# A change to a kernel

A Trainium2 kernel in raw Bass. Each change is traced through the code before it is run; then its result is given, and at the end why.

## The inputs

From the reference program:

~~~python
kernel_name = 'mk_gnn_ffn_d1_gnn_r8_1d9767'
~~~

The reference program's inputs, by name, type and shape:

~~~text
x: float32 [1250, 768]
src: int32 [40000]
dst: int32 [40000]
L0_gnn_W1: float32 [768, 768]
L0_gnn_a_src1: float32 [8, 96]
L0_gnn_a_dst1: float32 [8, 96]
L0_gnn_b1: float32 [768]
L0_gnn_W2: float32 [768, 768]
L0_gnn_a_src2: float32 [1, 768]
L0_gnn_a_dst2: float32 [1, 768]
L0_gnn_b2: float32 [768]
L0_ffn_phi: float32 [64, 16, 768]
L0_ffn_ln_g: float32 [64, 768]
L0_ffn_ln_b: float32 [64, 768]
L0_ffn_w1: float32 [64, 768, 1536]
L0_ffn_b1: float32 [64, 1536]
L0_ffn_w2: float32 [64, 1536, 768]
L0_ffn_b2: float32 [64, 768]
~~~

## The kernel

This version passes the check below. Parts that the changes do not touch are left out, as marked.

~~~python
from contextlib import ExitStack
import concourse.bass as bass
from concourse import mybir
from concourse.alu_op_type import AluOpType as ALU
F32 = mybir.dt.float32
BF16 = mybir.dt.bfloat16
F16 = mybir.dt.float16
U16 = mybir.dt.uint16
I32 = mybir.dt.int32
ACT = mybir.ActivationFunctionType
AX_X = mybir.AxisListType.X
RMAX = bass.bass_isa.ReduceOp.max
NODES = 1250
NP = 125
NT = NODES // NP
D = 768
KD = D // 128
HALF = D // 2
HEADS = 8
HC = D // HEADS
EDGES = 40000
NGROUP = 40
ECH = EDGES // NGROUP // NP
WIN = 50
NWIN = NODES // WIN
SLOPE = 0.2
NO_EDGE = -1e30
MAX_FLOOR = -1e20
EPS_LN = 1e-5
EPS_PHI = 1e-6
EPS_Z = 1e-16
NEXP = 64
PSLOT = 16
SLOTS = NEXP * PSLOT
ST = SLOTS // 128
GE = NEXP // ST
HID = 2 * D
KH = HID // 128
RING = 12
RW = HID
class Chain:
    def __init__(self, eng, sem):
        self.eng, self.sem, self.n, self.base, self.turn = eng, sem, 0, 0, 0
    def step(self, ins):
        ins.then_inc(self.sem, 1)
        self.n += 1
        self.eng.wait_ge(self.sem, self.turn + self.base + self.n)
    def enter(self, i, per):
        self.start, self.per, self.turn = self.n, per, i * per
    def leave(self, count):
        assert self.n - self.start == self.per, (self.n - self.start, self.per)
        self.n, self.turn = self.start, 0
        if isinstance(count, int):
            self.n += count * self.per
        else:
            self.base = count * self.per
def gnn_ffn(nc, x, src, dst, W1, a_src1, a_dst1, b1, W2, a_src2, a_dst2, b2,
            phi, ln_g, ln_b, w1, fb1, w2, fb2, out):
    with ExitStack() as ctx:
        WORDS = 53200
        arena = ctx.enter_context(nc.sbuf_tensor("arena", [128, WORDS], F32))
        ps = ctx.enter_context(nc.psum_tensor("ps", [128, 8, 512], F32))
        def sem(name):
            return ctx.enter_context(nc.semaphore(name))
        def at(off, *shape, parts=128, dtype=F32):
            n = 1
            for s in shape:
                n *= s
            size = 2 if dtype in (BF16, F16, U16) else 4
            words = (n * size + 3) // 4
            assert off + words <= WORDS, (off, words)
            v = arena[0:parts, off:off + words]
            if dtype != F32:
                v = v.bitcast(dtype)
            v = v[:, 0:n]
            if len(shape) == 2:
                v = v.rearrange("p (a b) -> p a b", b=shape[1])
            elif len(shape) == 3:
                v = v.rearrange("p (a b c) -> p a b c", b=shape[1], c=shape[2])
            elif len(shape) == 4:
                v = v.rearrange("p (a b c d) -> p a b c d", b=shape[1], c=shape[2], d=shape[3])
            return v
        H1 = at(0, NT, HEADS, HC + 1, parts=NP)
        CNT_OFF = 7760
        CNT3 = at(CNT_OFF, NT, NODES + WIN, parts=NP, dtype=U16)
        ALS_OFF = CNT_OFF + 6500
        ALS = at(ALS_OFF, HEADS, NODES, parts=NP)
        ALS2 = at(ALS_OFF + 6200, NODES, parts=NP)
        E_OFF = ALS_OFF + 10000
        X = at(E_OFF, NT, D, parts=NP)
        H2 = at(E_OFF, NT, D + 1, parts=NP)
        F_OFF = E_OFF + 7690
        NEGC = at(F_OFF, NODES, parts=NP, dtype=BF16)
        NEGS = at(F_OFF + 625, NT, NODES, parts=NP, dtype=BF16)
        neg_dram = nc.dram_tensor("neg_dram", (NT, NP, NODES), BF16, kind="Internal").ap()
        G_OFF = F_OFF + 6875
        W1A = at(G_OFF, KD, 2, HALF + 8)
        W2A = at(G_OFF, KD, 2, HALF + 1)
        WK = G_OFF + 4704
        TR = [at(WK + 1250 * r, NODES, parts=NP) for r in range(4)]
        TS = [at(F_OFF + 1875 + 1250 * r, NODES, parts=NP) for r in range(2)]
        PR = [at(WK + 5000, NT, NP, parts=NP), at(F_OFF + 4375, NT, NP, parts=NP)]
# ... lines 103 to 105 left out
        SM = WK + 8536
        IDENT = at(SM, 128)
        ALD = at(SM + 128, NT, HEADS, parts=NP)
        ALD2 = at(SM + 208, NT, parts=NP)
        M0 = at(SM + 218, HEADS, parts=NP)
        TN = at(SM + 226, HEADS, parts=NP)
        NM = at(SM + 234, HEADS, parts=NP)
        NL = at(SM + 320, HEADS, parts=NP)
        ALU8 = at(SM + 328, NT, HEADS, parts=NP)
        ALU8B = at(SM + 408, NT, parts=NP)
        RZ = at(SM + 242, HEADS, parts=NP)
        ALSN = [at(SM + 250 + 8 * s, HEADS, parts=NP) for s in range(2)]
        MV = at(SM + 266, NT, 2, parts=NP)
# ... lines 119 to 121 left out
        STD = at(SM + 286, NT, parts=NP)
        RSTD = at(SM + 296, NT, parts=NP)
        XH = [at(WK + 768 * s, D, parts=NP) for s in range(2)]
        XT = [at(WK + 1536 + 750 * s, KD, NP) for s in range(2)]
        AVEC = [at(WK + 3036 + 768 * s, 2, HALF) for s in range(2)]
        BST = at(WK + 4600, NT, 2, 6, parts=NP)
        SRCI = at(F_OFF, NGROUP, ECH, parts=NP, dtype=I32)
        DSTI = at(F_OFF + 320, NGROUP, ECH, parts=NP, dtype=I32)
        SRCF = at(F_OFF + 640, NGROUP * ECH, parts=NP)
        DSTF = at(F_OFF + 960, NGROUP, ECH, parts=NP)
        TA = at(F_OFF + 1280, NGROUP * ECH, parts=NP)
        KEYB = at(F_OFF + 1600, NGROUP * ECH, parts=NP)
        KEYA = at(F_OFF + 1920, NGROUP, ECH, parts=NP)
        KEY = at(F_OFF + 2240, NGROUP, ECH, parts=NP)
        TD = at(F_OFF + 2560, NGROUP, ECH, parts=NP)
        MK = at(F_OFF + 2880, NGROUP, ECH, parts=NP)
        GST = at(F_OFF + 3200, 2, NGROUP, parts=NP)
        GAR = at(F_OFF + 3280, 2, NGROUP, parts=NP)
        SPAN = at(F_OFF + 3360, NGROUP, parts=NP)
        FLG = at(F_OFF + 3400, 2, parts=NP)
        D0 = at(F_OFF + 3404, NGROUP, parts=NP)
        D0I = at(F_OFF + 3444, NGROUP, parts=NP, dtype=I32)
        WPI = at(F_OFF + 3484, 1, parts=NP, dtype=I32)
        IOI = at(F_OFF + 3500, NT * WIN, parts=NP, dtype=I32)
        IOB = at(F_OFF + 4000, 128, parts=NP, dtype=F16)
        IOK = at(F_OFF + 4064, NT * WIN, parts=NP, dtype=F16)
        OHR = 4
        OB = [at(F_OFF + 4320 + 64 * r, 128, parts=NP, dtype=F16) for r in range(OHR)]
        OK = [at(F_OFF + 4576 + 250 * r, NT * WIN, parts=NP, dtype=F16) for r in range(OHR)]
        CF = [at(WK + 1250 * r, NT, NP, parts=NP) for r in range(2)]
        AW = [at(768 * r, 2, HALF) for r in range(2)]
        AW2 = [at(WK + 6250, 2, HALF), at(WK + 5000, 2, HALF)]
        EL = at(WK + 5000, D, parts=NP)
        PHR = at(ALS_OFF, ST, D)
        B2R = at(WK + 7768, D, parts=NP)
        X2 = at(0, NT, D, parts=NP)
        CT_OFF = 7760
        CT = at(CT_OFF, ST, NODES)
        XH2_OFF = CT_OFF + 10000
        XH2 = at(XH2_OFF, NT, D + 1, parts=NP)
        L_OFF = XH2_OFF + 7690
        L = at(L_OFF, NT, SLOTS, parts=NP)
        PHT_OFF = L_OFF + 10240
        PHT = at(PHT_OFF, KD, SLOTS)
        XGT = at(PHT_OFF, KD, SLOTS)
        CM_OFF = PHT_OFF + 6144
        CMB = at(CM_OFF, SLOTS, parts=NP)
        PRE_OFF = CM_OFF + 1024
        GT = at(PRE_OFF, KD, NEXP)
        BT = at(PRE_OFF + 384, KD, NEXP)
        FB2T = at(PRE_OFF + 768, KD, NEXP)
        FB1T = at(PRE_OFF + 1152, KH, NEXP)
        FW = PRE_OFF + 1920
        XC = [at(FW + 768 * s, D, parts=NP) for s in range(2)]
        XCT = [at(FW + 1536 + 750 * s, KD, NP) for s in range(2)]
        XSW = at(FW, D)
        LC = [at(FW + 3040, SLOTS, parts=NP), at(FW + 5988, SLOTS, parts=NP)]
        CC = [at(FW + 4064, SLOTS, parts=NP), at(CM_OFF, SLOTS, parts=NP)]
        DIAG = at(FW + 3040, ST, 128)
        DC = [at(FW + 1536, NT, 128, parts=NP), at(FW + 2816, NT, 128, parts=NP)]
        SM2 = FW + 5088
        assert SM2 + 900 + SLOTS <= SM, (SM2, SM)
        CMX = at(SM2, ST, NT)
        CMN = at(SM2 + 80, ST)
        ONES = at(SM2 + 230, 128)
        NRM = at(SM2 + 360, KD, PSLOT)
        NRR = at(SM2 + 456, KD, PSLOT)
        RM = [at(SM2 + 580 + s, 1, parts=NP) for s in range(2)]
        RS = [at(SM2 + 582 + s, 1, parts=NP) for s in range(2)]
        RI = [at(SM2 + 584 + s, 1, parts=NP) for s in range(2)]
        CSI = at(SM2 + 555, 1)
        SST = at(SM2 + 556, 2, 6)
        SMV = at(SM2 + 568, 2)
        SSD = at(SM2 + 570, 1)
        SRD = at(SM2 + 571, 1)
        SQ = [at(FW, SLOTS), at(FW + 1024, SLOTS)]
        LDP = [at(FW + 2048, D, parts=NEXP), at(FW + 2816, D, parts=NEXP), at(FW + 3584, D, parts=NEXP)]
        LDB = at(L_OFF, HID, parts=NEXP)
        ring_off = [XH2_OFF + RW * s for s in range(11)] + [FW + 2816]
        RG = [at(o, RW) for o in ring_off]
        EW = FW
        CTC = at(EW, NODES)
        YT = at(EW + 1250, KD, 128)
        YS = at(EW + 2018, D)
        HB = at(EW + 4360, KH, PSLOT)
        HT = at(EW + 4552, KH, PSLOT)
        assert EW + 4744 <= SM
        L1_STEPS = 2 * HEADS + 7
        def PST(k, n, bank):
            v = ps[:, bank:min(bank + 3, 8), :].rearrange("p a (b n) -> p (a b) n", n=128)
            return v[:, k:k + n, 0:NP]
        def PSW(bank, n, width=128):
            return ps[:, bank:bank + 2, :].rearrange("p a (b n) -> p (a b) n", n=128)[:, 0:n, 0:width]
        x_in = sem("x_in"); w1_in = sem("w1_in"); avec_in = sem("avec_in"); edges_in = sem("edges_in")
# ... lines 216 to 246 left out
        w_in = [sem(f"w_in{s}") for s in range(RING)]
        w_used = sem("w_used"); hb_ready = sem("hb_ready"); h_ready = sem("h_ready")
        yT_ready = sem("yT_ready"); y_psum = sem("y_psum"); y_ready = sem("y_ready"); ctc_ready = sem("ctc_ready")
        part_psum = sem("part_psum"); part_added = sem("part_added"); out_done = sem("out_done")
# ... lines 251 to 253 left out
        def _(sp):
            for v, a in ((SRCI, src), (DSTI, dst)):
                sp.dma_start(v, a.rearrange("(g p j) -> p g j", p=NP, j=ECH)).then_inc(edges_in, 16)
            for v, a in zip(AVEC, (a_src1, a_dst1)):
                sp.dma_start(v.rearrange("p f c -> p (f c)"), a.rearrange("h c -> (h c)")[None, :].to_broadcast([128, D])).then_inc(avec_in, 16)
            for k in range(KD):
                sp.dma_start(W1A[:, k, :, 0:HALF], W1[128 * k:128 * k + 128, :].rearrange("p (f c) -> p f c", f=2)).then_inc(w1_in, 16)
            for i in range(NT):
                sp.dma_start(X[:, i, :], x[NP * i:NP * i + NP, :]).then_inc(x_in, 16)
            sp.dma_start(B1R, b1[None, :].to_broadcast([NP, D])).then_inc(b1row_in, 16)
            sp.wait_ge(h1_psum, NT)
            for k in range(KD):
                sp.dma_start(W2A[:, k, :, 0:HALF], W2[128 * k:128 * k + 128, :].rearrange("p (f c) -> p f c", f=2)).then_inc(w2_in, 16)
            for v, a in zip(AVEC, (a_src2, a_dst2)):
                sp.dma_start(v.rearrange("p f c -> p (f c)"), a[0:1, :].to_broadcast([128, D])).then_inc(avec2_in, 16)
            with sp.Fori(0, NT // 2) as t:
                for s in range(2):
                    sp.wait_ge(neg_ready, t * 2 + (s + 1) + 1)
                    sp.dma_start(neg_dram[bass.ds(t * 2 + s, 1)].rearrange("o p n -> p (o n)"), NEGS[:, bass.ds(t * 2 + s, 1), :].rearrange("p o n -> p (o n)")).then_inc(neg_saved, 16)
            sp.wait_ge(neg_saved, 16 * NT)
            with sp.Fori(0, NT) as i:
                sp.wait_ge(masked, i * HEADS + 1)
                sp.dma_start(NEGC, neg_dram[bass.ds(i, 1)].rearrange("o p n -> p (o n)")).then_inc(neg_in, 16)
            sp.wait_ge(masked, NT * HEADS + 1)
            sp.dma_start(NEGC, neg_dram[0]).then_inc(neg2_in, 16)
            sp.wait_ge(o_psum, NT * HEADS + 2)
            for i in range(NT):
                sp.dma_start(X2[:, i, :], x[NP * i:NP * i + NP, :]).then_inc(x_again, 16)
            sp.dma_start(PHR, phi.rearrange("n p d -> (n p) d").rearrange("(t q) d -> q t d", q=128)).then_inc(phi_in, 16)
            sp.wait_ge(o1_ready, NT + 1)
            sp.dma_start(B2R, b2[None, :].to_broadcast([NP, D])).then_inc(b2row_in, 16)
            with sp.Fori(1, NT) as i:
                sp.wait_ge(masked2, i)
                sp.dma_start(NEGC, neg_dram[bass.ds(i, 1)].rearrange("o p n -> p (o n)")).then_inc(neg2_in, 16)
            sp.wait_ge(x2_ready, NT + 2)
            for v, a in zip(LDP, (ln_g, ln_b, fb2)):
                sp.dma_start(v, a).then_inc(par_in, 16)
            sp.dma_start(LDB, fb1).then_inc(par_in, 16)
            with sp.Fori(0, NEXP) as e:
                for s in range(RING):
                    sp.wait_ge(w_used, e * RING + (s + 1))
                    if s < KD:
                        rows = w1[bass.ds(e, 1), 128 * s:128 * s + 128, :].rearrange("o p h -> (o p) h")
                        sp.dma_start(RG[s], rows).then_inc(w_in[s], 16)
                    else:
                        k = 2 * (s - KD)
                        rows = w2[bass.ds(e, 1), 128 * k:128 * k + 256, :].rearrange("o (j p) d -> p (o j) d", p=128)
                        sp.dma_start(RG[s].rearrange("p (j d) -> p j d", j=2), rows).then_inc(w_in[s], 16)
            for i in range(NT):
                sp.wait_ge(part_added, NT * (ST - 1) + i + 3)
                sp.dma_start(out[NP * i:NP * i + NP, :], X2[:, i, :]).then_inc(out_done, 16)
            sp.wait_ge(out_done, 16 * NT)
        @block.gpsimd
        def _(pool):
            g = nc.gpsimd
            c = Chain(pool, pool_c)
            c.step(g.memset(IDENT, 0.0))
            g.affine_select(out=IDENT, in_=IDENT, compare_op=ALU.not_equal, fill=1.0, base=0,
                            pattern=[[-1, 128]], channel_multiplier=1).then_inc(ident_ready, 1)
            g.iota(IOI, pattern=[[1, NT * WIN]], base=1, channel_multiplier=0).then_inc(iota_ready, 1)
            g.memset(at(CNT_OFF, NT * (NODES + WIN) // 2, parts=NP), 0.0).then_inc(cnt_zero, 1)
            pool.wait_ge(span_ready, 2)
            g.partition_all_reduce(GAR.rearrange("p a b -> p (a b)"), GST.rearrange("p a b -> p (a b)"), NP, RMAX).then_inc(span_all, 1)
            pool.wait_ge(wa_ready, 2 * KD)
            g.memset(H1[:, :, :, HC:HC + 1], 1.0).then_inc(h1_ones, 1)
            pool.sem_inc(summed, 2)
            with pool.Fori(0, NT) as i:
                for h in range(HEADS):
                    pool.wait_ge(upper_ready, i * HEADS + (h + 1))
                    g.tensor_tensor(TR[h % 4], TR[h % 4], TS[h % 2], ALU.add).then_inc(summed, 1)
            pool.wait_ge(h2_stored, NT + 1)
            g.memset(H2[:, :, D:D + 1], 1.0).then_inc(h2_ones, 1)
            pool.wait_ge(x_again, 16 * NT)
            pool.wait_ge(b2row_in, 16)
            for i in range(NT):
                g.tensor_tensor(X2[:, i, :], X2[:, i, :], B2R, ALU.add).then_inc(xb_ready, 1)
                if i == 0:
                    pool.sem_inc(summed2, 2)
            with pool.Fori(0, NT // 2) as t:
                for s in range(2):
                    pool.wait_ge(upper2_ready, t * 2 + (s + 1))
                    g.tensor_tensor(TR[s], TR[s], TS[s], ALU.add).then_inc(summed2, 1)
            pool.wait_ge(phT_psum, ST)
            pool.wait_ge(x2_ready, NT + 2)
            g.memset(ONES, 1.0).then_inc(ones_ready, 1)
            g.memset(XH2[:, :, D:D + 1], 1.0).then_inc(ones_ready, 1)
            pool.sem_inc(xh2_stored, 2)
            pool.sem_inc(l_stored, 2)
            with pool.Fori(0, NT // 2) as t:
                for s in range(2):
                    pool.wait_ge(xc_ready, t * 2 + (s + 1))
                    g.tensor_copy(XH2[:, bass.ds(t * 2 + s, 1), 0:D].rearrange("p o d -> p (o d)"), XC[s]).then_inc(xh2_stored, 1)
                for s in range(2):
                    pool.wait_ge(lc_ready, t * 2 + (s + 3))
                    g.tensor_copy(L[:, bass.ds(t * 2 + s, 1), :].rearrange("p o d -> p (o d)"), LC[s]).then_inc(l_stored, 1)
            pool.wait_ge(xg_ready, ST + 1)
            pool.wait_ge(cT_stored, NT + 1)
            with pool.Fori(0, ST) as gr:
                pool.wait_ge(part_psum, gr * NT + 1)
                g.tensor_copy(CTC, CT[:, bass.ds(gr, 1), :].rearrange("p o n -> p (o n)")).then_inc(ctc_ready, 1)
        @block.scalar
        def _(act):
# ... lines 356 to 361 left out
            with act.Fori(0, NT // 2) as t:
                for s in range(2):
                    act.wait_ge(xT_psum, t * 2 + (s + 1) + 1)
                    a.copy(XT[s][:, 0:3, :], ps[:, 2 * s, 0:375].rearrange("p (a b) -> p a b", b=NP))
                    a.copy(XT[s][:, 3:6, :], ps[:, 2 * s + 1, 0:375].rearrange("p (a b) -> p a b", b=NP)).then_inc(xT_ready, 1)
                for s in range(2):
                    act.wait_ge(h1_psum, t * 2 + (s + 1))
# ... lines 369 to 385 left out
            with act.Fori(0, NT) as i:
                def upper(h):
                    act.wait_ge(masked, i * HEADS + (h + 1) + 1)
                    act.wait_ge(summed, i * HEADS + (h + 1))
                    a.activation(TS[h % 2], TR[h % 4], ACT.Relu, scale=(1 - SLOPE) / SLOPE,
                                 bias=ALU8[:, bass.ds(i, 1), h:h + 1].rearrange("p a b -> p (a b)")).then_inc(upper_ready, 1)
# ... lines 392 to 407 left out
                a.copy(ALD2[:, bass.ds(i, 1)], ps[0:NP, 4, HALF:HALF + 1])
                a.copy(ALS2N[:, bass.ds(i, 1)], ps[0:NP, 3, HALF:HALF + 1]).then_inc(h2_stored, 1)
            act.wait_ge(als2_psum, 1)
            a.copy(ALS2.rearrange("p (a n) -> p a n", n=NP), PST(0, NT, 0)[0:NP]).then_inc(als2_stored, 1)
            act.wait_ge(ald2_scaled, 1)
            with act.Fori(0, NT // 2) as t:
# ... lines 414 to 424 left out
            for s in range(ST):
                act.wait_ge(phT_psum, s + 1)
                a.copy(PHT[:, :, 128 * s:128 * s + 128], PSW(2 * (s % 2), KD)).then_inc(phT_stored, 1)
            act.wait_ge(par_psum, 1)
            for q, w in enumerate((GT, BT, FB2T)):
                a.copy(w, ps[:, 4 + q, 0:KD * NEXP].rearrange("p (k n) -> p k n", n=NEXP))
            act.wait_ge(par_psum, 2)
            a.copy(FB1T[:, 0:8, :], ps[:, 0, :].rearrange("p (k n) -> p k n", n=NEXP))
            a.copy(FB1T[:, 8:12, :], ps[:, 1, 0:4 * NEXP].rearrange("p (k n) -> p k n", n=NEXP)).then_inc(par_stored, 1)
            act.wait_ge(nrm_ready, 1)
            a.activation(NRM, NRM, ACT.Sqrt).then_inc(nrs_ready, 1)
# ... lines 436 to 438 left out
            with act.Fori(0, NT // 2) as t:
# ... lines 440 to 444 left out
                for s in range(2):
                    act.wait_ge(l_psum, t * 2 + (s + 1))
                    act.wait_ge(l_stored, t * 2 + (s + 1))
                    act.wait_ge(lT_psum, t * 2 + (s + 1))
                    a.copy(LC[s].rearrange("p (a n) -> p a n", n=512), ps[0:NP, 2 + 2 * s:4 + 2 * s, :]).then_inc(lc_ready, 1)
                    act.wait_ge(rm_ready, t * 2 + (s + 1))
                    act.wait_ge(cT_psum, t * 2 + (s + 1))
                    a.activation(CC[s], LC[s], ACT.Exp, bias=RM[s], accum_out=RS[s]).then_inc(ce_ready, 1)
                for s in range(2):
                    act.wait_ge(cT_psum, t * 2 + (s + 3))
                    a.copy(CT[:, :, bass.ds((t * 2 + s) * NP, NP)], PSW(6, ST, NP)).then_inc(cT_stored, 1)
            act.wait_ge(cmb_psum, 1)
            a.copy(CMB.rearrange("p (a n) -> p a n", n=512), ps[0:NP, 4:6, :]).then_inc(cmb_stored, 1)
            def disp(s, p):
                act.wait_ge(ds_ready, s + 1)
                a.activation(DC[p], DC[p], ACT.Exp).then_inc(dexp_ready, 1)
            def spread(s):
                act.wait_ge(xsv_ready, s + 1)
                a.activation(SSD, SSD, ACT.Sqrt).then_inc(xstd_ready, 1)
            def body(t, more):
                disp(2 * t + 1, 1)
                spread(2 * t)
                if more:
                    disp(2 * t + 2, 0)
                spread(2 * t + 1)
# ... lines 470 to 473 left out
            with act.Fori(0, ST) as gr:
                with act.Fori(0, GE) as q:
                    act.wait_ge(hb_ready, gr * GE + q + 1)
                    a.activation(HT, HB, ACT.Gelu).then_inc(h_ready, 1)
                act.wait_ge(y_psum, gr + 2)
                a.copy(YS.rearrange("p (f d) -> p f d", f=2), ps[:, 2:4, 0:HALF]).then_inc(y_ready, 1)
        @block.vector
        def _(dve):
# ... lines 482 to 576 left out
            def shift(al, j, done):
                c.step(v.tensor_scalar(TN[:, j:j + 1], M0[:, j:j + 1], 1 / SLOPE, al, ALU.mult, ALU.add))
                c.step(v.scalar_tensor_tensor(out=NM[:, j:j + 1], in0=TN[:, j:j + 1], scalar=SLOPE, in1=TN[:, j:j + 1],
                                              op0=ALU.mult, op1=ALU.max))
                v.scalar_tensor_tensor(out=NL[:, j:j + 1], in0=al, scalar=SLOPE, in1=NM[:, j:j + 1],
                                       op0=ALU.mult, op1=ALU.subtract).then_inc(done, 1)
# ... lines 583 to 585 left out
                def mask(h):
                    if h == 0:
                        dve.wait_ge(neg_in, i * 16 + 16)
                    dve.wait_ge(eT_psum, i * HEADS + (h + 1))
                    dve.sem_inc(slot_taken, 1)
                    v.tensor_tensor_reduce(out=TR[h % 4], in0=NEGC, in1=ALS[:, h, :], scale=SLOPE, scalar=MAX_FLOOR,
                                           op0=ALU.add, op1=ALU.max, accum_out=M0[:, h:h + 1]).then_inc(masked, 1)
                    dve.wait_ge(masked, i * HEADS + (h + 1) + 1)
                    shift(ALD[:, bass.ds(i, 1), h:h + 1].rearrange("p a b -> p (a b)"), h, shift_ready)
# ... lines 595 to 622 left out
            def mask2(i, s):
                dve.wait_ge(neg2_in, i * 16 + 16)
                dve.wait_ge(als2_stored, 1)
                dve.sem_inc(slot_taken, 1)
                v.tensor_tensor_reduce(out=TR[s], in0=NEGC, in1=ALS2, scale=SLOPE, scalar=MAX_FLOOR,
                                       op0=ALU.add, op1=ALU.max, accum_out=M0[:, s:s + 1]).then_inc(masked2, 1)
                dve.wait_ge(masked2, i + 1)
                shift(ALD2[:, bass.ds(i, 1)], s, shift2_ready)
            def weights2(i, s):
                dve.wait_ge(eT2_psum, i + 1)
                v.tensor_tensor(PR[s], PST(0, NT, 0)[0:NP], CNT3[:, :, bass.ds(i * NP, NP)], ALU.mult).then_inc(p2_ready, 1)
# ... lines 634 to 646 left out
            def body2(t, i, more):
                c.enter(t, 2 * 6 + (2 * 2 if more else 0))
                for s in range(2):
                    weights2(i + s, s)
                for s in range(2):
                    if more:
                        mask2(i + (2 + s), s)
                for s in range(2):
                    finish2(i + s, s)
# ... lines 656 to 709 left out
            def less(s, p):
                dve.wait_ge(xs_psum, s + 1)
                v.tensor_tensor(DC[p], L[:, :, bass.ds(s * 128, 128)],
                                CMB[:, bass.ds(s * 128, 128)].unsqueeze(1).to_broadcast([NP, NT, 128]), ALU.add).then_inc(ds_ready, 1)
# ... lines 714 to 728 left out
            def gain(s, p):
                dve.wait_ge(xsT_psum, s + 2)
                xg = XGT[:, :, bass.ds(s * 128, 128)].rearrange("p k (n q) -> p k n q", q=PSLOT)
                c.step(v.tensor_tensor(xg, PSW(4 + 2 * p, KD).rearrange("p k (n q) -> p k n q", q=PSLOT),
                                       GT[:, :, bass.ds(s * GE, GE)].unsqueeze(3).to_broadcast([128, KD, GE, PSLOT]), ALU.mult))
                v.tensor_tensor(xg, xg, BT[:, :, bass.ds(s * GE, GE)].unsqueeze(3).to_broadcast([128, KD, GE, PSLOT]),
                                ALU.add).then_inc(xg_ready, 1)
            def body3(t, a, more):
                c.enter(t, 2 * 7)
                less(a + 1, 1)
                inputs(a, 0)
                gain(a, 0)
                if more:
                    less(a + 2, 0)
                inputs(a + 1, 1)
                gain(a + 1, 1)
# ... lines 745 to 752 left out
            with dve.Fori(0, ST) as gr:
                with dve.Fori(0, GE) as q:
                    e = gr * GE + q
                    dve.wait_ge(w_used, e * RING + (RING + KD))
                    v.tensor_tensor(HB, ps[:, 0, 0:KH * PSLOT].rearrange("p (k n) -> p k n", n=PSLOT),
                                    FB1T[:, :, bass.ds(e, 1)].to_broadcast([128, KH, PSLOT]), ALU.add).then_inc(hb_ready, 1)
                    dve.wait_ge(w_used, e * RING + 2 * RING)
                    dve.wait_ge(y_psum, gr + 1)
                    v.tensor_tensor(YT[:, :, bass.ds(q * PSLOT, PSLOT)], ps[:, 1, 0:KD * PSLOT].rearrange("p (k n) -> p k n", n=PSLOT),
                                    FB2T[:, :, bass.ds(e, 1)].to_broadcast([128, KD, PSLOT]), ALU.add).then_inc(yT_ready, 1)
                for m in range(NT):
                    dve.wait_ge(part_psum, gr * NT + (m + 2))
                    xm = X2[:, m, :].rearrange("p (f d) -> p f d", f=2)
                    v.tensor_tensor(xm, ps[0:NP, 4 + 2 * (m % 2):6 + 2 * (m % 2), 0:HALF], xm, ALU.add).then_inc(part_added, 1)
        @block.tensor
        def _(pe):
# ... lines 769 to 816 left out
                def turn(h):
                    pe.wait_ge(e_ready, i * HEADS + (h + 1))
                    if h >= 2:
                        pe.wait_ge(p_ready, i * HEADS + (h - 1))
                    else:
                        pe.wait_ge(h2_stored, i + 1)
                    for k in range(NT):
                        last = m.transpose(PST(k, 1, 3 * (h % 2))[0:NP, 0, :], TR[h % 4][:, NP * k:NP * k + NP], IDENT[0:NP, 0:NP])
                    last.then_inc(eT_psum, 1)
# ... lines 826 to 851 left out
            def turn2(i, s):
                pe.wait_ge(e2_ready, i + 1)
                pe.wait_ge(p2_ready, i + 1)
                for k in range(NT):
                    last = m.transpose(PST(k, 1, 0)[0:NP, 0, :], TR[s][:, NP * k:NP * k + NP], IDENT[0:NP, 0:NP])
                last.then_inc(eT2_psum, 1)
            def gather2(i, s):
                pe.wait_ge(p2_ready, i + 2)
                pe.wait_ge(x2_ready, i + 1)
                for f in range(2):
                    for k in range(NT):
                        last = m.matmul(ps[0:NP, 3 + 2 * s + f, 0:HALF + f], PR[s][:, k, :], H2[:, k, f * HALF:f * HALF + HALF + f],
                                        start=(k == 0), stop=(k == NT - 1))
                last.then_inc(o2_psum, 1)
            def body(i, more):
                turn2(i + 1, 1)
                gather2(i, 0)
                if more:
                    turn2(i + 2, 0)
                gather2(i + 1, 1)
# ... lines 872 to 885 left out
            pe.wait_ge(par_in, 64)
            for q in range(3):
# ... lines 888 to 891 left out
            for k in range(KH):
                last = m.transpose(ps[:, k // 8, NEXP * (k % 8):NEXP * (k % 8) + NEXP], LDB[:, 128 * k:128 * k + 128], IDENT[0:NEXP, 0:NEXP])
# ... lines 894 to 934 left out
            def sums(s, p):
                pe.wait_ge(dexp_ready, s + 1)
                pe.wait_ge(xs_ready, s + 1)
                for f in range(2):
                    for k in range(NT):
                        last = m.matmul(ps[:, 2 * p + f, 0:HALF + f], DC[p][:, k, :], XH2[:, k, f * HALF:f * HALF + HALF + f],
                                        start=(k == 0), stop=(k == NT - 1))
                last.then_inc(xs_psum, 1)
            def flip(s, p):
                pe.wait_ge(xs_ready, s + 3)
                pe.wait_ge(xg_ready, s + 1)
                for k in range(KD):
                    last = m.transpose(PSW(4 + 2 * p, KD)[:, k, :], XSW[:, 128 * k:128 * k + 128], IDENT)
                last.then_inc(xsT_psum, 1)
            def body(s, more):
                sums(s + 1, 1)
                flip(s, 0)
                if more:
                    sums(s + 2, 0)
                flip(s + 1, 1)
# ... lines 955 to 961 left out
            pe.sem_inc(w_used, RING)
            pe.sem_inc(y_psum, 1)
            pe.sem_inc(yT_ready, 1)
            pe.sem_inc(part_psum, 1)
            pe.sem_inc(part_added, 2)
            with pe.Fori(0, ST) as gr:
                with pe.Fori(0, GE) as q:
                    e = gr * GE + q
                    for s in range(KD):
                        pe.wait_ge(w_in[s], e * 16 + 16)
                        for j in range(KH):
                            last = m.matmul(ps[:, 0, PSLOT * j:PSLOT * j + PSLOT], RG[s][:, 128 * j:128 * j + 128], XGT[:, s, bass.ds(e * PSLOT, PSLOT)],
                                            start=(s == 0 and j == 0), stop=(s == KD - 1), skip_group_check=True)
                        last.then_inc(w_used, 1)
                    pe.wait_ge(h_ready, e + 1)
                    pe.wait_ge(yT_ready, e + 1)
                    for s in range(KD, RING):
                        pe.wait_ge(w_in[s], e * 16 + 16)
                        for j in range(2):
                            k = 2 * (s - KD) + j
                            for d in range(KD):
                                last = m.matmul(ps[:, 1, PSLOT * d:PSLOT * d + PSLOT], RG[s][:, D * j + 128 * d:D * j + 128 * d + 128], HT[:, k, :],
                                                start=(k == 0 and d == 0), stop=(k == KH - 1), skip_group_check=True)
                        last.then_inc(w_used, 1)
                pe.wait_ge(yT_ready, gr * GE + (GE + 1))
                for k in range(KD):
                    last = m.transpose(ps[:, 2 + k // 3, 128 * (k % 3):128 * (k % 3) + 128], YT[:, k, :], IDENT)
                last.then_inc(y_psum, 1)
                pe.wait_ge(y_ready, gr + 1)
                pe.wait_ge(ctc_ready, gr + 1)
                for i in range(NT):
                    pe.wait_ge(part_added, gr * NT + (i + 1))
                    for f in range(2):
                        last = m.matmul(ps[0:NP, 4 + 2 * (i % 2) + f, 0:HALF], CTC[:, NP * i:NP * i + NP], YS[:, f * HALF:f * HALF + HALF], start=True, stop=True)
                    last.then_inc(part_psum, 1)
_INS = ["x", "src", "dst", "L0_gnn_W1", "L0_gnn_a_src1", "L0_gnn_a_dst1", "L0_gnn_b1", "L0_gnn_W2", "L0_gnn_a_src2",
        "L0_gnn_a_dst2", "L0_gnn_b2", "L0_ffn_phi", "L0_ffn_ln_g", "L0_ffn_ln_b", "L0_ffn_w1", "L0_ffn_b1",
        "L0_ffn_w2", "L0_ffn_b2"]
_OUTS = [((NODES, D), "float32")]
def kernel(**inputs):
# ... lines 1002 to 1007 left out
    for name in _INS:
        a = _np.ascontiguousarray(inputs[name])
        arrays[f"in_{name}_dram"] = a
        args.append(nc.dram_tensor(f"in_{name}_dram", a.shape, _mybir.dt.from_np(a.dtype), kind="ExternalInput").ap())
    for i, (shape, dtype) in enumerate(_OUTS):
        dt = _mybir.dt.from_np(_np.dtype(dtype))
        args.append(nc.dram_tensor(f"out_{i}_dram", shape, dt, kind="ExternalOutput").ap())
# ... lines 1015 to 1018 left out
~~~

## The check

Each version is built for the chip and then run in the instruction-level simulator with its race detector on. The run must end, and the outputs must be finite and agree with the reference within bounds. A version can fail by a data race, a semaphore race, a deadlock, NaN or inf, wrong values, a read of memory that it has not written, or a refusal by the build. The simulator fills memory that was never written with NaN and refuses most reads of bytes that still belong to an earlier tile.

## Change 1, to the kernel above

~~~diff
--- before.py
+++ after.py
@@ -36,8 +36,13 @@
 GE = NEXP // ST
 HID = 2 * D
 KH = HID // 128
-RING = 12
-RW = HID
+QUAD = 4
+SUB = GE // QUAD
+RING = 3
+RW = QUAD * HID
+USES = KD * SUB
+PADDED = 3 * PSLOT
+NPB = 3
 class Chain:
     def __init__(self, eng, sem):
         self.eng, self.sem, self.n, self.base, self.turn = eng, sem, 0, 0, 0
@@ -161,7 +166,8 @@
         XH2 = at(XH2_OFF, NT, D + 1, parts=NP)
         L_OFF = XH2_OFF + 7690
         L = at(L_OFF, NT, SLOTS, parts=NP)
-        PHT_OFF = L_OFF + 10240
+        PHT_OFF = XH2_OFF + RING * RW
+        assert PHT_OFF >= L_OFF + NT * SLOTS
         PHT = at(PHT_OFF, KD, SLOTS)
         XGT = at(PHT_OFF, KD, SLOTS)
         CM_OFF = PHT_OFF + 6144
@@ -169,9 +175,8 @@
         PRE_OFF = CM_OFF + 1024
         GT = at(PRE_OFF, KD, NEXP)
         BT = at(PRE_OFF + 384, KD, NEXP)
-        FB2T = at(PRE_OFF + 768, KD, NEXP)
-        FB1T = at(PRE_OFF + 1152, KH, NEXP)
-        FW = PRE_OFF + 1920
+        FB1T = at(PRE_OFF + 768, KH, NEXP)
+        FW = PRE_OFF + 1536
         XC = [at(FW + 768 * s, D, parts=NP) for s in range(2)]
         XCT = [at(FW + 1536 + 750 * s, KD, NP) for s in range(2)]
         XSW = at(FW, D)
@@ -195,23 +200,25 @@
         SSD = at(SM2 + 570, 1)
         SRD = at(SM2 + 571, 1)
         SQ = [at(FW, SLOTS), at(FW + 1024, SLOTS)]
-        LDP = [at(FW + 2048, D, parts=NEXP), at(FW + 2816, D, parts=NEXP), at(FW + 3584, D, parts=NEXP)]
+        LDP = [at(FW + 2048, D, parts=NEXP), at(FW + 2816, D, parts=NEXP)]
         LDB = at(L_OFF, HID, parts=NEXP)
-        ring_off = [XH2_OFF + RW * s for s in range(11)] + [FW + 2816]
-        RG = [at(o, RW) for o in ring_off]
-        EW = FW
-        CTC = at(EW, NODES)
-        YT = at(EW + 1250, KD, 128)
-        YS = at(EW + 2018, D)
-        HB = at(EW + 4360, KH, PSLOT)
-        HT = at(EW + 4552, KH, PSLOT)
-        assert EW + 4744 <= SM
+        RG = [at(XH2_OFF + RW * s, QUAD, HID) for s in range(RING)]
+        CTC = at(CM_OFF, NODES)
+        XGS = at(FW - 128, KD, QUAD, PADDED)
+        HTS = at(FW + 1024, KH, QUAD, PADDED)
+        HS = at(FW + 3328, HID)
+        HB = at(FW + 4864, KH, 128)
+        YS = at(SM + 128, D)
+        B2G = at(FW + 6400, D)
+        assert CM_OFF + NODES <= PRE_OFF + 768 and FW + 7168 <= SM
         L1_STEPS = 2 * HEADS + 7
         def PST(k, n, bank):
             v = ps[:, bank:min(bank + 3, 8), :].rearrange("p a (b n) -> p (a b) n", n=128)
             return v[:, k:k + n, 0:NP]
         def PSW(bank, n, width=128):
             return ps[:, bank:bank + 2, :].rearrange("p a (b n) -> p (a b) n", n=128)[:, 0:n, 0:width]
+        def pairs(v, k):
+            return v.rearrange("p (c n j) -> p c j n", j=2, n=128)[:, k // 2, k % 2, :]
         x_in = sem("x_in"); w1_in = sem("w1_in"); avec_in = sem("avec_in"); edges_in = sem("edges_in")
         b1row_in = sem("b1row_in"); w2_in = sem("w2_in"); avec2_in = sem("avec2_in"); x_again = sem("x_again")
         b2row_in = sem("b2row_in"); phi_in = sem("phi_in"); par_in = sem("par_in"); fb1_in = sem("fb1_in")
@@ -245,8 +252,9 @@
         ds_ready = sem("ds_ready"); dexp_ready = sem("dexp_ready"); xs_psum = sem("xs_psum"); xsv_ready = sem("xsv_ready")
         xstd_ready = sem("xstd_ready"); xs_ready = sem("xs_ready"); xsT_psum = sem("xsT_psum"); xg_ready = sem("xg_ready")
         w_in = [sem(f"w_in{s}") for s in range(RING)]
-        w_used = sem("w_used"); hb_ready = sem("hb_ready"); h_ready = sem("h_ready")
-        yT_ready = sem("yT_ready"); y_psum = sem("y_psum"); y_ready = sem("y_ready"); ctc_ready = sem("ctc_ready")
+        w_used = sem("w_used"); xgs_zero = sem("xgs_zero"); xgs_ready = sem("xgs_ready"); h_psum = sem("h_psum"); hs_ready = sem("hs_ready")
+        hT_psum = sem("hT_psum"); hb_ready = sem("hb_ready"); h_ready = sem("h_ready"); y_psum = sem("y_psum"); ys_ready = sem("ys_ready")
+        b2g_in = sem("b2g_in"); ctc_ready = sem("ctc_ready")
         part_psum = sem("part_psum"); part_added = sem("part_added"); out_done = sem("out_done")
         nodes = "(i p) d -> p i d"
         block = ctx.enter_context(nc.Block())
@@ -286,21 +294,35 @@
                 sp.wait_ge(masked2, i)
                 sp.dma_start(NEGC, neg_dram[bass.ds(i, 1)].rearrange("o p n -> p (o n)")).then_inc(neg2_in, 16)
             sp.wait_ge(x2_ready, NT + 2)
-            for v, a in zip(LDP, (ln_g, ln_b, fb2)):
+            for v, a in zip(LDP, (ln_g, ln_b)):
                 sp.dma_start(v, a).then_inc(par_in, 16)
             sp.dma_start(LDB, fb1).then_inc(par_in, 16)
-            with sp.Fori(0, NEXP) as e:
-                for s in range(RING):
-                    sp.wait_ge(w_used, e * RING + (s + 1))
-                    if s < KD:
-                        rows = w1[bass.ds(e, 1), 128 * s:128 * s + 128, :].rearrange("o p h -> (o p) h")
-                        sp.dma_start(RG[s], rows).then_inc(w_in[s], 16)
-                    else:
-                        k = 2 * (s - KD)
-                        rows = w2[bass.ds(e, 1), 128 * k:128 * k + 256, :].rearrange("o (j p) d -> p (o j) d", p=128)
-                        sp.dma_start(RG[s].rearrange("p (j d) -> p j d", j=2), rows).then_inc(w_in[s], 16)
+            def fetch(weights, g, phase):
+                for u in range(USES):
+                    k, b, slot = u // SUB, u % SUB, u % RING
+                    sp.wait_ge(w_used, phase * USES + (u + 1))
+                    for q in range(0, QUAD, 2):
+                        e = g * GE + (SUB * q + b)
+                        if weights is w1:
+                            rows = w1[bass.ds(e, 2, step=SUB), 128 * k:128 * k + 128, :].rearrange("q p h -> p q h")
+                        else:
+                            rows = w2[bass.ds(e, 2, step=SUB), 256 * k:256 * k + 256, :].rearrange("q (p j) d -> p q (j d)", j=2)
+                        sp.dma_start(RG[slot][:, q:q + 2, :], rows).then_inc(w_in[slot], 16)
+            def fetch_b2(g):
+                sp.wait_ge(ys_ready, g + 1)
+                for e in range(GE):
+                    sp.dma_start(B2G[PSLOT * e:PSLOT * e + PSLOT, :], fb2[bass.ds(g * GE + e, 1), :].to_broadcast([PSLOT, D])).then_inc(b2g_in, 16)
+            with sp.Fori(0, 1) as t:
+                fetch(w1, t, t)
+            with sp.Fori(0, ST - 1) as t:
+                fetch(w1, t + 1, t * 2 + 1)
+                fetch_b2(t)
+                fetch(w2, t, t * 2 + 2)
+            with sp.Fori(ST - 1, ST) as t:
+                fetch_b2(t)
+                fetch(w2, t, t * 2 + 1)
             for i in range(NT):
-                sp.wait_ge(part_added, NT * (ST - 1) + i + 3)
+                sp.wait_ge(part_added, 2 * NT * (ST - 1) + 2 * i + 2 + NPB)
                 sp.dma_start(out[NP * i:NP * i + NP, :], X2[:, i, :]).then_inc(out_done, 16)
             sp.wait_ge(out_done, 16 * NT)
         @block.gpsimd
@@ -348,9 +370,17 @@
                     g.tensor_copy(L[:, bass.ds(t * 2 + s, 1), :].rearrange("p o d -> p (o d)"), LC[s]).then_inc(l_stored, 1)
             pool.wait_ge(xg_ready, ST + 1)
             pool.wait_ge(cT_stored, NT + 1)
-            with pool.Fori(0, ST) as gr:
-                pool.wait_ge(part_psum, gr * NT + 1)
-                g.tensor_copy(CTC, CT[:, bass.ds(gr, 1), :].rearrange("p o n -> p (o n)")).then_inc(ctc_ready, 1)
+            for v in (XGS, HTS):
+                g.memset(v.rearrange("p k q c -> p (k q) c")[:, :, PSLOT:2 * PSLOT], 0.0).then_inc(xgs_zero, 1)
+            def spaced(i):
+                for b in range(SUB):
+                    g.tensor_copy(XGS[:, :, :, 2 * PSLOT * b:2 * PSLOT * b + PSLOT],
+                                  XGT[:, :, bass.ds(i * 128, 128)].rearrange("p k (q b r) -> p k q b r", b=SUB, r=PSLOT)[:, :, :, b, :]).then_inc(xgs_ready, 1)
+            with pool.Fori(0, ST) as i:
+                pool.wait_ge(h_psum, i + 1)
+                spaced(i)
+                pool.wait_ge(part_psum, i * (2 * NT) + 1)
+                g.tensor_copy(CTC, CT[:, bass.ds(i, 1), :].rearrange("p o n -> p (o n)")).then_inc(ctc_ready, 1)
         @block.scalar
         def _(act):
             a = nc.scalar
@@ -426,7 +456,7 @@
                 act.wait_ge(phT_psum, s + 1)
                 a.copy(PHT[:, :, 128 * s:128 * s + 128], PSW(2 * (s % 2), KD)).then_inc(phT_stored, 1)
             act.wait_ge(par_psum, 1)
-            for q, w in enumerate((GT, BT, FB2T)):
+            for q, w in enumerate((GT, BT)):
                 a.copy(w, ps[:, 4 + q, 0:KD * NEXP].rearrange("p (k n) -> p k n", n=NEXP))
             act.wait_ge(par_psum, 2)
             a.copy(FB1T[:, 0:8, :], ps[:, 0, :].rearrange("p (k n) -> p k n", n=NEXP))
@@ -471,12 +501,19 @@
             with act.Fori(0, ST // 2 - 1) as t:
                 body(t, True)
             body(ST // 2 - 1, False)
-            with act.Fori(0, ST) as gr:
-                with act.Fori(0, GE) as q:
-                    act.wait_ge(hb_ready, gr * GE + q + 1)
-                    a.activation(HT, HB, ACT.Gelu).then_inc(h_ready, 1)
-                act.wait_ge(y_psum, gr + 2)
-                a.copy(YS.rearrange("p (f d) -> p f d", f=2), ps[:, 2:4, 0:HALF]).then_inc(y_ready, 1)
+            act.wait_ge(xgs_zero, 2)
+            act.sem_inc(hs_ready, 1)
+            act.sem_inc(h_ready, 1)
+            with act.Fori(0, ST) as g:
+                act.wait_ge(h_psum, g + 2)
+                act.wait_ge(hT_psum, g + 1)
+                a.copy(HS.rearrange("p (j n) -> p j n", n=512), ps[:, 0:3, :]).then_inc(hs_ready, 1)
+                act.wait_ge(hb_ready, g + 2)
+                act.wait_ge(y_psum, g + 1)
+                for b in range(SUB):
+                    last = a.activation(HTS.rearrange("p k q c -> p (k q) c")[:, :, 2 * PSLOT * b:2 * PSLOT * b + PSLOT],
+                                        HB.rearrange("p k (q b r) -> p (k q) b r", b=SUB, r=PSLOT)[:, :, b, :], ACT.Gelu)
+                last.then_inc(h_ready, 1)
         @block.vector
         def _(dve):
             v = nc.vector
@@ -750,20 +787,35 @@
             c.leave(ST // 2 - 1)
             body3(0, ST - 2, False)
             dve.wait_ge(xg_ready, ST + 1)
-            with dve.Fori(0, ST) as gr:
-                with dve.Fori(0, GE) as q:
-                    e = gr * GE + q
-                    dve.wait_ge(w_used, e * RING + (RING + KD))
-                    v.tensor_tensor(HB, ps[:, 0, 0:KH * PSLOT].rearrange("p (k n) -> p k n", n=PSLOT),
-                                    FB1T[:, :, bass.ds(e, 1)].to_broadcast([128, KH, PSLOT]), ALU.add).then_inc(hb_ready, 1)
-                    dve.wait_ge(w_used, e * RING + 2 * RING)
-                    dve.wait_ge(y_psum, gr + 1)
-                    v.tensor_tensor(YT[:, :, bass.ds(q * PSLOT, PSLOT)], ps[:, 1, 0:KD * PSLOT].rearrange("p (k n) -> p k n", n=PSLOT),
-                                    FB2T[:, :, bass.ds(e, 1)].to_broadcast([128, KD, PSLOT]), ALU.add).then_inc(yT_ready, 1)
-                for m in range(NT):
-                    dve.wait_ge(part_psum, gr * NT + (m + 2))
-                    xm = X2[:, m, :].rearrange("p (f d) -> p f d", f=2)
-                    v.tensor_tensor(xm, ps[0:NP, 4 + 2 * (m % 2):6 + 2 * (m % 2), 0:HALF], xm, ALU.add).then_inc(part_added, 1)
+            dve.sem_inc(hb_ready, 1)
+            dve.sem_inc(ys_ready, 1)
+            dve.sem_inc(part_added, NPB)
+            def hidden(g):
+                dve.wait_ge(hT_psum, g + 2)
+                dve.wait_ge(h_ready, g + 1)
+                v.tensor_tensor(HB.rearrange("p k (e r) -> p k e r", r=PSLOT),
+                                ps[:, 5:8, :].rearrange("p a (b e r) -> p (a b) e r", e=GE, r=PSLOT),
+                                FB1T[:, :, bass.ds(g * GE, GE)].unsqueeze(3).to_broadcast([128, KH, GE, PSLOT]), ALU.add).then_inc(hb_ready, 1)
+            def results(g):
+                dve.wait_ge(y_psum, g + 2)
+                dve.wait_ge(b2g_in, g * (16 * GE) + 16 * GE)
+                dve.wait_ge(part_psum, g * (2 * NT) + 1)
+                v.tensor_tensor(YS.rearrange("p (f d) -> p f d", f=2), ps[:, 3:5, 0:HALF], B2G.rearrange("p (f d) -> p f d", f=2),
+                                ALU.add).then_inc(ys_ready, 1)
+            def onto(g):
+                for n in range(2 * NT):
+                    dve.wait_ge(part_psum, g * (2 * NT) + (n + 2))
+                    xm = X2[:, n // 2, HALF * (n % 2):HALF * (n % 2) + HALF]
+                    v.tensor_tensor(xm, ps[0:NP, 5 + n % NPB, 0:HALF], xm, ALU.add).then_inc(part_added, 1)
+            with dve.Fori(0, 2) as t:
+                hidden(t)
+            with dve.Fori(0, ST - 2) as t:
+                results(t)
+                onto(t)
+                hidden(t + 2)
+            with dve.Fori(ST - 2, ST) as t:
+                results(t)
+                onto(t)
         @block.tensor
         def _(pe):
             m = nc.tensor
@@ -883,14 +935,14 @@
                 for k in range(KD):
                     last = m.transpose(PSW(2 * (s % 2), KD)[:, k, :], PHR[:, s, 128 * k:128 * k + 128], IDENT)
                 last.then_inc(phT_psum, 1)
-            pe.wait_ge(par_in, 64)
-            for q in range(3):
+            pe.wait_ge(par_in, 48)
+            for q in range(2):
                 for k in range(KD):
                     last = m.transpose(ps[:, 4 + q, NEXP * k:NEXP * k + NEXP], LDP[q][:, 128 * k:128 * k + 128], IDENT[0:NEXP, 0:NEXP])
             last.then_inc(par_psum, 1)
             pe.wait_ge(phT_stored, ST)
             for k in range(KH):
-                last = m.transpose(ps[:, k // 8, NEXP * (k % 8):NEXP * (k % 8) + NEXP], LDB[:, 128 * k:128 * k + 128], IDENT[0:NEXP, 0:NEXP])
+                last = m.transpose(ps[:, k // 8, NEXP * (k % 8):NEXP * (k % 8) + NEXP], pairs(LDB, k), IDENT[0:NEXP, 0:NEXP])
             last.then_inc(par_psum, 1)
             pe.wait_ge(par_stored, 1)
             pe.wait_ge(phn_ready, KD)
@@ -959,41 +1011,65 @@
                 body(t * 2, True)
             body(ST - 2, False)
             pe.wait_ge(xg_ready, ST + 1)
+            pe.wait_ge(xgs_zero, 2)
+            for free in (h_psum, hT_psum, y_psum, part_psum):
+                pe.sem_inc(free, 1)
             pe.sem_inc(w_used, RING)
-            pe.sem_inc(y_psum, 1)
-            pe.sem_inc(yT_ready, 1)
-            pe.sem_inc(part_psum, 1)
-            pe.sem_inc(part_added, 2)
-            with pe.Fori(0, ST) as gr:
-                with pe.Fori(0, GE) as q:
-                    e = gr * GE + q
-                    for s in range(KD):
-                        pe.wait_ge(w_in[s], e * 16 + 16)
-                        for j in range(KH):
-                            last = m.matmul(ps[:, 0, PSLOT * j:PSLOT * j + PSLOT], RG[s][:, 128 * j:128 * j + 128], XGT[:, s, bass.ds(e * PSLOT, PSLOT)],
-                                            start=(s == 0 and j == 0), stop=(s == KD - 1), skip_group_check=True)
-                        last.then_inc(w_used, 1)
-                    pe.wait_ge(h_ready, e + 1)
-                    pe.wait_ge(yT_ready, e + 1)
-                    for s in range(KD, RING):
-                        pe.wait_ge(w_in[s], e * 16 + 16)
-                        for j in range(2):
-                            k = 2 * (s - KD) + j
-                            for d in range(KD):
-                                last = m.matmul(ps[:, 1, PSLOT * d:PSLOT * d + PSLOT], RG[s][:, D * j + 128 * d:D * j + 128 * d + 128], HT[:, k, :],
-                                                start=(k == 0 and d == 0), stop=(k == KH - 1), skip_group_check=True)
-                        last.then_inc(w_used, 1)
-                pe.wait_ge(yT_ready, gr * GE + (GE + 1))
-                for k in range(KD):
-                    last = m.transpose(ps[:, 2 + k // 3, 128 * (k % 3):128 * (k % 3) + 128], YT[:, k, :], IDENT)
+            def up(g, phase):
+                pe.wait_ge(xgs_ready, g * SUB + SUB)
+                pe.wait_ge(hs_ready, g + 1)
+                for u in range(USES):
+                    k, b, slot = u // SUB, u % SUB, u % RING
+                    pe.wait_ge(w_in[slot], phase * (32 * USES // RING) + 32 * (u // RING + 1))
+                    for j in range(HID // 512):
+                        for q in range(QUAD):
+                            last = m.matmul(ps[32 * q:32 * q + 32, j, :], XGS[:, k, q, PSLOT * b:PSLOT * b + 32],
+                                            RG[slot][:, q, 512 * j:512 * j + 512], start=(u == 0), stop=(u == USES - 1), skip_group_check=True)
+                    last.then_inc(w_used, 1)
+                last.then_inc(h_psum, 1)
+            def turn_h(g):
+                pe.wait_ge(hs_ready, g + 2)
+                pe.wait_ge(hb_ready, g + 1)
+                for k in range(KH):
+                    last = m.transpose(ps[:, 5 + k // 4, 128 * (k % 4):128 * (k % 4) + 128], pairs(HS, k), IDENT)
+                last.then_inc(hT_psum, 1)
+            def down(g, phase):
+                pe.wait_ge(h_ready, g + 2)
+                pe.wait_ge(ys_ready, g + 1)
+                for u in range(USES):
+                    k, b, slot = u // SUB, u % SUB, u % RING
+                    pe.wait_ge(w_in[slot], phase * (32 * USES // RING) + 32 * (u // RING + 1))
+                    for j in range(2):
+                        for f in range(2):
+                            for q in range(QUAD):
+                                last = m.matmul(ps[32 * q:32 * q + 32, 3 + f, 0:HALF], HTS[:, 2 * k + j, q, PSLOT * b:PSLOT * b + 32],
+                                                RG[slot][:, q, D * j + HALF * f:D * j + HALF * f + HALF],
+                                                start=(u == 0 and j == 0), stop=(u == USES - 1 and j == 1), skip_group_check=True)
+                    last.then_inc(w_used, 1)
                 last.then_inc(y_psum, 1)
-                pe.wait_ge(y_ready, gr + 1)
-                pe.wait_ge(ctc_ready, gr + 1)
-                for i in range(NT):
-                    pe.wait_ge(part_added, gr * NT + (i + 1))
-                    for f in range(2):
-                        last = m.matmul(ps[0:NP, 4 + 2 * (i % 2) + f, 0:HALF], CTC[:, NP * i:NP * i + NP], YS[:, f * HALF:f * HALF + HALF], start=True, stop=True)
-                    last.then_inc(part_psum, 1)
+            def combine(g):
+                pe.wait_ge(ys_ready, g + 2)
+                pe.wait_ge(ctc_ready, g + 1)
+                for n in range(2 * NT):
+                    i, f = n // 2, n % 2
+                    pe.wait_ge(part_added, g * (2 * NT) + (n + 1))
+                    m.matmul(ps[0:NP, 5 + n % NPB, 0:HALF], CTC[:, NP * i:NP * i + NP], YS[:, f * HALF:f * HALF + HALF],
+                             start=True, stop=True).then_inc(part_psum, 1)
+            with pe.Fori(0, 2) as t:
+                up(t, t)
+                turn_h(t)
+            with pe.Fori(0, 1) as t:
+                down(t, t + 2)
+            with pe.Fori(0, ST - 2) as t:
+                up(t + 2, t * 2 + 3)
+                combine(t)
+                pe.wait_ge(part_added, t * (2 * NT) + (2 * NT + NPB))
+                turn_h(t + 2)
+                down(t + 1, t * 2 + 4)
+            with pe.Fori(ST - 2, ST - 1) as t:
+                combine(t)
+                down(t + 1, t * 2 + 3)
+                combine(t + 1)
 _INS = ["x", "src", "dst", "L0_gnn_W1", "L0_gnn_a_src1", "L0_gnn_a_dst1", "L0_gnn_b1", "L0_gnn_W2", "L0_gnn_a_src2",
         "L0_gnn_a_dst2", "L0_gnn_b2", "L0_ffn_phi", "L0_ffn_ln_g", "L0_ffn_ln_b", "L0_ffn_w1", "L0_ffn_b1",
         "L0_ffn_w2", "L0_ffn_b2"]
~~~

### Trace

1. Hunks in order.
- Constants: RING 12→3, RW = 6144, QUAD = 4, SUB = 2, USES = 12, PADDED = 48, NPB = 3.
- Layout: PHT_OFF moves. FB2T goes, FB1T moves to PRE_OFF + 768 and FW to PRE_OFF + 1536. LDP has two entries. New RG, CTC, XGS, HTS, HS, HB, YS, B2G and `pairs`.
- Semaphores: xgs_zero, xgs_ready, h_psum, hs_ready, hT_psum, ys_ready and b2g_in come in; yT_ready and y_ready go.
- SP: `fetch`, `fetch_b2`, and a new count for the out wait.
- Pool: two memsets, `spaced`, CTC copy.
- ACT: HS copy from banks 0-2, Gelu into HTS.
- DVE: `hidden`, `results`, `onto`.
- PE: par_in 48, `up`, `turn_h`, `down`, `combine`.

2. Offsets in words. ALS_OFF = 14260, E_OFF = 24260, F_OFF = 31950, G_OFF = 38825, WK = 43529, SM = 52065. XH2_OFF = 17760 and L ends at 25450 + 10240 = 35690. PHT_OFF = 17760 + 18432 = 36192, so that assert holds. CM_OFF = 42336, PRE_OFF = 43360, FW = 44896, SM2 = 49984. The asserts: SM2 + 1924 = 51908 ≤ 52065; FW + 7168 = 52064 ≤ 52065; CTC ends at 43586 ≤ 44128. YS ends at 52961, inside 53200. The build's space checks hold.

3. New buffers against neighbours. HTS has 12·4·48 = 2304 words, FW+1024 to FW+3328. HS runs to FW+4864, HB to FW+6400, B2G to FW+7168; these abut exactly. XGS has 6·4·48 = 1152 words, 44768 to 45920. FB1T has 12·64 = 768 words, 44128 to 44896. Do XGS and FB1T share bytes? Yes: words 44768 to 44895, which are FB1T rows k = 10 and k = 11 and the first 128 words of XGS k = 0 (q = 0, q = 1, part of q = 2). FB1T is still live, since `hidden` reads `FB1T[:, :, bass.ds(g * GE, GE)]` for every g.

4. Who writes the shared words, and when? ACT fills FB1T before par_stored. Pool's memset over columns 16 to 31 of each q hits shared words 16-31, 64-79 and 112-127, long after and ordered by xg_ready. Then `spaced(i)` with b = 0 writes shared words 0-15, 48-63 and 96-111. `hidden(0)` reads k = 10, experts 0-7, which are shared words 0-7. So the bias there is already an activation from `spaced(0)`.

5. Is `spaced(1)` ordered with `hidden(0)`? Pool reaches `spaced(1)` after `pool.wait_ge(h_psum, i + 1)` with 2, which up(0) supplies (1 pre-set plus 1). DVE reaches `hidden(0)` after `hT_psum` ≥ 2 (turn_h(0)) and `h_ready` ≥ 1 (pre-set). turn_h(0) depends on up(0) and the ACT copy of HS, and on no Pool instruction later than `spaced(0)`. In the other direction Pool waits on nothing that DVE raises after `hidden(0)`. The write of words 0-7 by Pool and their read by DVE hang on two separate branches from up(0), with nothing between them. By the Trainium skill's architecture page the engines run in parallel and meet only at semaphores. This is an unordered access pair, present on every schedule.

6. Pool's loop against PE. Trip i = 0: h_psum ≥ 1, spaced(0) brings xgs_ready to 2, part_psum ≥ 1 is met, CTC is copied. Trip i = 1: spaced(1) brings xgs_ready to 4, then `pool.wait_ge(part_psum, i * (2 * NT) + 1)` asks for 21. part_psum is 1 until combine(0) adds 20. PE does up(0), turn_h(0), up(1), turn_h(1), down(0), then `up(t + 2, t * 2 + 3)`, which is up(2). Its first wait is xgs_ready ≥ 2·2 + 2 = 6. Only spaced(2) can supply the last 2, and it follows Pool's wait for 21. combine(0) follows up(2) on PE. The cycle closes: a certain deadlock as well, but later than hidden(0).

7. Does anything stop the run before hidden(0)? Weights: phase 0, u = 0 waits w_used ≥ 1, with 3 pre-set. u = 3 waits 4, met by the first use. Each use adds 32 to its slot, and PE waits 32·(u//3 + 1) + 128·phase, so it takes full counts only. SP's phases are 0; 2t+1 and 2t+2; 15. PE's are 0, 1, 2, then 2t+3 and 2t+4, then 15. They agree.

8. `up` matmuls: XGS columns 16b to 16b+32 hold data then zeros for b = 0, zeros then data for b = 1. Output partitions 32q to 32q+32 give row 32q + 16b + r, expert 2q + b, matching `SUB * q + b`. `start` at u = 0 clears one bank × quadrant, and each (j, q) has its own, so by the Trainium skill's PSUM page no group clears another's bits.

9. PSUM sharing: up uses banks 0-2, ACT's copy is fenced by hs_ready; down uses 3-4, fenced by ys_ready; transposes and combine use 5-7, fenced by hb_ready, ys_ready and part_added. No collision precedes hidden(0).

10. The b1 layout: HS transposed by `pairs` takes h = 256c + 2n + j, FB1T is built with the same `pairs(LDB, k)`, and w2 rows come as `(p j)` of a 256 block. These agree. par_in is 3·16 = 48. The first writes to RG, XGS and HTS come after xg_ready ≥ ST + 1, when the readers of L, XSW and DC have finished.

11. Weighing. The unordered pair, spaced(1) writing XGS over FB1T against hidden(0) reading FB1T, occurs in the first group. The deadlock at up(2) / part_psum ≥ 21 is equally certain but comes two groups later, and the corrupted bias would only show in outputs that are never reached. Two faults are certain; the race is expected to be reported first, with the hang as the alternative if the detector does not flag that pair.

Verdict before the run: it fails with a data race (chance of passing: 2 in 100).

### Result

The version was refused by the build.

~~~text
AssertionError: I-4348: 2 semaphore updates (w_used, h_psum) on one instruction; bass accepts 1. The compiler would reject h_psum. Put h_psum on a later instruction.
  line 1091, in kernel: gnn_ffn(nc, *args)
  line 819, in gnn_ffn: @block.tensor
  line 1059, in _: up(t, t)
  line 1029, in up: last.then_inc(h_psum, 1)
~~~

## Trying a fix

The message says that one instruction carries two semaphore updates, `w_used` and `h_psum`; bass accepts one. In `up`, the last pass of the `u` loop puts `w_used` on its last matmul, and `last.then_inc(h_psum, 1)` adds the second. `down` repeats the slip with `y_psum`. A repair must signal after the matmuls complete: PE waits for `phase * USES + (USES + RING)` on `w_used`, which each slot's last matmul raises, and then increments. A bare increment would not prove completion. The refusal hid two faults already traced. Steps 3 to 5 found `XGS` over `FB1T`: it moves up 128 words, and `HB` shares `HS`'s last 128 words, whose uses alternate. Step 6 found the wait for 21: Pool must fill `XGS` one group ahead of `CTC`.

~~~diff
--- before.py
+++ after.py
@@ -205,7 +205,7 @@
         RG = [at(XH2_OFF + RW * s, QUAD, HID) for s in range(RING)]
         CTC = at(CM_OFF, NODES)
-        XGS = at(FW - 128, KD, QUAD, PADDED)
-        HTS = at(FW + 1024, KH, QUAD, PADDED)
-        HS = at(FW + 3328, HID)
+        XGS = at(FW, KD, QUAD, PADDED)
+        HTS = at(FW + 1152, KH, QUAD, PADDED)
+        HS = at(FW + 3456, HID)
         HB = at(FW + 4864, KH, 128)
         YS = at(SM + 128, D)
@@ -377,9 +377,15 @@
                     g.tensor_copy(XGS[:, :, :, 2 * PSLOT * b:2 * PSLOT * b + PSLOT],
                                   XGT[:, :, bass.ds(i * 128, 128)].rearrange("p k (q b r) -> p k q b r", b=SUB, r=PSLOT)[:, :, :, b, :]).then_inc(xgs_ready, 1)
-            with pool.Fori(0, ST) as i:
-                pool.wait_ge(h_psum, i + 1)
-                spaced(i)
+            def counts(i):
                 pool.wait_ge(part_psum, i * (2 * NT) + 1)
                 g.tensor_copy(CTC, CT[:, bass.ds(i, 1), :].rearrange("p o n -> p (o n)")).then_inc(ctc_ready, 1)
+            pool.wait_ge(h_psum, 1)
+            spaced(0)
+            with pool.Fori(0, ST - 1) as i:
+                pool.wait_ge(h_psum, i + 2)
+                spaced(i + 1)
+                counts(i)
+            with pool.Fori(ST - 1, ST) as i:
+                counts(i)
         @block.scalar
         def _(act):
@@ -508,4 +514,5 @@
                 act.wait_ge(h_psum, g + 2)
                 act.wait_ge(hT_psum, g + 1)
+                act.wait_ge(h_ready, g + 1)
                 a.copy(HS.rearrange("p (j n) -> p j n", n=512), ps[:, 0:3, :]).then_inc(hs_ready, 1)
                 act.wait_ge(hb_ready, g + 2)
@@ -1027,5 +1034,6 @@
                                             RG[slot][:, q, 512 * j:512 * j + 512], start=(u == 0), stop=(u == USES - 1), skip_group_check=True)
                     last.then_inc(w_used, 1)
-                last.then_inc(h_psum, 1)
+                pe.wait_ge(w_used, phase * USES + (USES + RING))
+                pe.sem_inc(h_psum, 1)
             def turn_h(g):
                 pe.wait_ge(hs_ready, g + 2)
@@ -1047,5 +1055,6 @@
                                                 start=(u == 0 and j == 0), stop=(u == USES - 1 and j == 1), skip_group_check=True)
                     last.then_inc(w_used, 1)
-                last.then_inc(y_psum, 1)
+                pe.wait_ge(w_used, phase * USES + (USES + RING))
+                pe.sem_inc(y_psum, 1)
             def combine(g):
                 pe.wait_ge(ys_ready, g + 2)
~~~

Each matmul keeps one update, and the wait before the increment makes the signal follow completion. `spaced(2)` now precedes the wait for 21, so `up(2)` can start. `HB` from FW + 4864 overlaps `HS` up to FW + 4992: `hidden` writes after the transposes read, and the copy to `HS` waits for the last Gelu. The risks are that shared range, a left-out use of a moved word, and the parts of `down` and `combine` that the build never reached. Chance of passing: 77 in 100.

The patched version passed the check.

The pass confirms that the patched version builds and runs clean; it was not run on a chip. For the check the patch cures the double update and keeps the change. PE's wait after each phase orders more than needed: consumers could wait on `w_used`, and PE gives up queueing past the phase end. "each slot's last matmul" is wrong: `w_used` rises once per trip of `u`, four times per slot and phase. "Each matmul keeps one update" should read at most one: in `up` and `down` only the last matmul of a trip carries any. The layout, Pool and `h_ready` hunks were not tested alone.

## Why change 1 failed

The rule comes from the build: a matmul carries at most one semaphore update. Leaving a Python loop does not make a new instruction, so `last` still names the matmul already marked in the final trip. Before the change, each printed `last` received a single `then_inc`. The refusal for `down` was not run, because the build stopped earlier.

On a chip. The build refuses this version, so no program exists and nothing reaches a chip.

The trace in hindsight. Step 7 asked whether anything stops the run before `hidden(0)` and counted only weights. Step 8 checked the matmul's operands and `start` flags, but neither step looked at what follows the loop. Step 5 used "1 pre-set plus 1" for `h_psum`, taking its increment as valid.

Steps 3 to 5 and step 6 describe further faults by reading; no run showed either. The patched version has neither: `XGS` starts at FW, where `FB1T` ends, and Pool runs `spaced(2)` before the wait for 21. Step 11 ranked these two first, though a refusal by the build precedes any run.

To carry over. When a change adds a `then_inc`, find the instruction that it lands on and count all the updates there before tracing any run. A `then_inc` on `last` after a loop lands on the final trip's instruction, which may already carry one.
